# A change to a kernel

A Trainium2 kernel in raw Bass. Each change is traced through the code before it is run; then its result is given, and at the end why.

## The inputs

The reference program's inputs, by name, type and shape:

~~~text
x: float32 [8, 512, 256]
cond_1024: float32 [8, 256]
mask_BxS_bk1: bool [8, 512]
L0_cond_Wq: float32 [256, 256]
L0_cond_bq: float32 [256]
L0_cond_Wk: float32 [256, 256]
L0_cond_bk: float32 [256]
L0_cond_Wv: float32 [256, 256]
L0_cond_bv: float32 [256]
L0_cond_Wo: float32 [256, 256]
L0_cond_bo: float32 [256]
L0_cond_Wln1: float32 [256, 512]
L0_cond_bln1: float32 [512]
L0_cond_Wln2: float32 [256, 512]
L0_cond_bln2: float32 [512]
L0_cond_W1: float32 [256, 1024]
L0_cond_b1: float32 [1024]
L0_cond_W2: float32 [1024, 256]
L0_cond_b2: float32 [256]
L1_cond_W_mod: float32 [256, 1536]
L1_cond_b_mod: float32 [1536]
L1_cond_W_qkv: float32 [256, 3072]
L1_cond_W_out: float32 [1024, 256]
L1_cond_b_out: float32 [256]
L1_cond_W1: float32 [256, 1024]
L1_cond_b1: float32 [1024]
L1_cond_W2: float32 [1024, 256]
L1_cond_b2: float32 [256]
L2_cond_qkv_w: float32 [768, 256]
L2_cond_qkv_b: float32 [768]
L2_cond_proj_w: float32 [256, 256]
L2_cond_proj_b: float32 [256]
L2_cond_fc1_w: float32 [1024, 256]
L2_cond_fc1_b: float32 [1024]
L2_cond_fc2_w: float32 [256, 1024]
L2_cond_fc2_b: float32 [256]
L2_cond_ada_w: float32 [1536, 256]
L2_cond_ada_b: float32 [1536]
L3_cond_norm1_w: float32 [256]
L3_cond_norm1_b: float32 [256]
L3_cond_norm2_w: float32 [256]
L3_cond_norm2_b: float32 [256]
L3_cond_adaln1_W: float32 [256, 768]
L3_cond_adaln1_b: float32 [768]
L3_cond_adaln2_W: float32 [256, 768]
L3_cond_adaln2_b: float32 [768]
L3_cond_in_proj_W: float32 [256, 1024]
L3_cond_conv_w: float32 [512, 1, 4]
L3_cond_conv_b: float32 [512]
L3_cond_x_proj_W: float32 [512, 80]
L3_cond_dt_proj_W: float32 [16, 512]
L3_cond_dt_proj_b: float32 [512]
L3_cond_A_log: float32 [512, 32]
L3_cond_Dp: float32 [512]
L3_cond_out_proj_W: float32 [512, 256]
L3_cond_w1: float32 [256, 384]
L3_cond_w2: float32 [256, 384]
L3_cond_w3: float32 [384, 256]
~~~

## The kernel

This version passes the check below. Parts that the changes do not touch are left out, as marked.

~~~python
import concourse.bass as bass
from concourse import mybir
import math
from contextlib import ExitStack
from dataclasses import dataclass
FP32 = mybir.dt.float32
FP32R = mybir.dt.float32r
BF16 = mybir.dt.bfloat16
U8 = mybir.dt.uint8
ALU = mybir.AluOpType
ACT = mybir.ActivationFunctionType
AX = mybir.AxisListType
P = 128
B, T, D = 8, 512, 256
TT = T // P
DC = D // P
H = 16
GH = 4
NG = H // GH
MLP = 4 * D
MC = MLP // P
SPLIT = 3
Q_PART = (0, 0, 1, 1, 0, 2)
K_PART = (0, 1, 0, 1, 2, 0)
HD = 16
# ... lines 26 to 36 left out
HID = (int(2 / 3 * 2 * D) + 63) // 64 * 64
# ... lines 38 to 49 left out
    def at(self, name, n):
        return self.of[name], self.batch * self.each.get(name, 0) + n
BASE, END = 51744, 229344
# ... lines 53 to 68 left out
class First:
# ... lines 70 to 101 left out
    def transpose(self, nc, pe, ident, c, to):
        if c == 0:
            pe.wait_ge(*self.S.at("xn", TT))
        for t in range(TT):
            last = nc.tensor.transpose(to[:, t * P:(t + 1) * P], self.xn[:, t, c * P:(c + 1) * P], ident[:, :])
        last.then_inc(self.S["hT_filled"], 1)
    def modulate(self, nc, act, c, of):
        if c == 0:
            act.wait_ge(*self.S.at("cur_ahead", 1))
        act.wait_ge(*self.S.at("hT_filled", c + 1))
        nc.scalar.activation(self.hT[:, c, :], of, ACT.Identity, bias=self.cur[:, self.shift + c:self.shift + c + 1],
                             scale=self.cur[:, self.scale + c:self.scale + c + 1]).then_inc(self.S["hT"], 1)
# ... lines 114 to 120 left out
class Norm:
    def __init__(self, sb, S, ident, half, eps):
        self.S, self.ident, self.half, self.eps = S, ident, half, eps
        self.st = sb("ln_stats", [P, 2, TT, 6], FP32)
        self.mv = sb("ln_mean_var", [P, 2, TT, 2], FP32)
        self.ve = sb("ln_var_eps", [P, 2, TT], FP32)
        self.rs = sb("ln_rstd", [P, 2, TT], FP32)
        self.xn = sb("ln_xn", [P, TT, D], FP32)
# ... lines 129 to 132 left out
        S = self.S
# ... lines 134 to 139 left out
        S = self.S
# ... lines 141 to 147 left out
        S = self.S
# ... lines 149 to 154 left out
        S = self.S
# ... lines 156 to 161 left out
    def scalar(self, nc, act, n, banks, hT, cur, scale, shift):
        S = self.S
        for c in range(DC):
            act.wait_ge(*S.at("hT_filled", DC * n + c + 1))
            nc.scalar.activation(hT[:, c, :], banks[c], ACT.Identity, bias=cur[:, shift + c:shift + c + 1],
                                 scale=cur[:, scale + c:scale + c + 1]).then_inc(S["hT"], 1)
class NormAhead:
    def __init__(self, norm, consts, sb, hT, mod0, n_mod, scale, shift):
        self.norm, self.x, self.mod, self.hT = norm, consts["x"], consts["mod"], hT
        self.mod0, self.n_mod, self.scale, self.shift = mod0, n_mod, scale, shift
        self.cur = sb("cur_ahead", [P, n_mod], FP32)
# ... lines 173 to 179 left out
    def take_columns(self, nc, dve, b):
        nc.vector.tensor_copy(self.cur[:, :], self.mod[:, bass.ds(b, 1), self.mod0:self.mod0 + self.n_mod]
                              .rearrange("p b m -> p (b m)")).then_inc(self.norm.S["cur_ahead"], 1)
# ... lines 183 to 185 left out
    def scalar(self, nc, act, n, banks):
        act.wait_ge(self.norm.S["cur_ahead"], 1)
# ... lines 188 to 203 left out
class Gates:
    def __init__(self, nc, tag, sb, S, mod, columns):
        self.S, self.mod, self.columns = S, mod, columns
        self.rows = sb("gate_rows", [P, len(columns), D], FP32)
        self.dram = nc.dram_tensor(f"{tag}_gates_dram", (B, len(columns), D), FP32, kind="Internal").ap()
    def columns_out(self, sp):
        for k, column in enumerate(self.columns):
            for c in range(DC):
                sp.dma_start(self.dram[:, k, c * P:(c + 1) * P].rearrange("b p -> p b"),
                             self.mod[:, :, column + c],
                             allow_slow_non_contiguous=True).then_inc(self.S["gate_out"], 16)
    def rows_in(self, sp, b):
        if b == 0:
            sp.wait_ge(self.S["gate_out"], 16 * DC * len(self.columns))
        sp.dma_start(self.rows[:, :, :].rearrange("p k n -> p (k n)"),
                     self.dram[b].rearrange("k n -> (k n)").unsqueeze(0)
                     .broadcast_to([P, len(self.columns) * D])).then_inc(self.S["gate_rows"], 16)
def residual(nc, dve, S, banks, bias, gate, tmp, x_b, n, filled):
    steps = (bias is not None) + (gate is not None) + 1
    for k in range(2):
        done = 2 * steps * n + steps * k
# ... lines 225 to 228 left out
        for n_row, (row, op) in enumerate(rows):
            nc.vector.tensor_tensor(tmp[:, k, :, :], tmp[:, k, :, :] if n_row else y, over(row), op)\
                .then_inc(S["res"], 1)
            dve.wait_ge(*S.at("res", done + n_row + 1))
# ... lines 233 to 236 left out
def mlp_tensor(nc, pe, S, banks, hT, w1, w2, g, norm, ahead=None):
# ... lines 238 to 258 left out
def mlp_scalar(nc, act, S, banks, b1, g, func, ahead):
    for j in range(MC):
        act.wait_ge(*S.at("up_filled", j + 1))
        nc.scalar.activation(g[:, j, :], banks[2 + j % 4], func, bias=b1[:, j:j + 1]).then_inc(S["gelu"], 1)
        if j + 1 == AHEAD_AT:
            ahead()
class Modulation:
    FIRST, REST = range(0, MOD1), range(MOD1, MODS)
    def __init__(self, nc, consts, io, sb, banks):
        self.nc, self.io, self.c = nc, io, consts
        self.mod, self.ident, self.ones = consts["mod"], consts["ident"], consts["ones"]
# ... lines 270 to 282 left out
        self.done = 0
# ... lines 284 to 308 left out
    def constants(self, pool):
        nc, s_c = self.nc, self.s_consts
        nc.gpsimd.memset(self.ident[:, :], 0.0).then_inc(s_c, 1)
        pool.wait_ge(s_c, 1)
        nc.gpsimd.affine_select(out=self.ident[:, :], in_=self.ident[:, :], compare_op=ALU.not_equal, fill=1.0,
                                base=0, pattern=[[-1, P]], channel_multiplier=1).then_inc(s_c, 1)
        nc.gpsimd.memset(self.ones[:, :], 1.0).then_inc(s_c, 1)
# ... lines 316 to 320 left out
    def fill(self, pe, m):
# ... lines 322 to 336 left out
    def columns(self, dve, n, scales):
# ... lines 338 to 343 left out
        dve.wait_ge(self.s_steps, self.done)
        for col in scales:
            self.step(nc.vector.tensor_scalar(mod[:, :, col:col + DC], mod[:, :, col:col + DC], 1.0, None, ALU.add))
        dve.wait_ge(self.s_steps, self.done)
    def first_columns(self, dve):
        self.columns(dve, 0, [MOD0, MOD0 + 2 * DC])
    def rest_columns(self, dve):
# ... lines 351 to 358 left out
        dve.wait_ge(self.s_steps, self.done)
# ... lines 360 to 369 left out
def narrow_attention_layer(nc, consts, io, tag, mod0, eps, masked, pool_of, regions):
    ident, ones, mod = consts["ident"], consts["ones"], consts["mod"]
# ... lines 372 to 380 left out
    TILES = H * TT
    GT = GH * TT
    LEAD = 24
    LATER = TILES - LEAD
    SLOTS = 3 * GH
    CH = H // DC
    GATES_AT = TILES + 6
    SUMS_AT = LEAD + (NG - 1) * GT + 8
    SPREADS_AT = (SUMS_AT + 4, SUMS_AT + 6, SUMS_AT + 8)
    AHEAD_AT_UP = 7
    QK_BANKS, V_BANKS, UP_BANKS, EARLY_MAX_BANK = (7, 6, 0, 1), (2, 3), (4, 5, 2, 3), 4
    RES_STEPS = 3 if gated else 2
    STATS_AT, SCALED_AT, FILLED_AT = LEAD + 10, LEAD + 14, TILES + 2
# ... lines 394 to 398 left out
    if True:
        sb = Arena(nc, tag, regions)
        wq, wk, wv = (sb(f"w{n}", [P, DC, D], FP32) for n in "qkv")
        wo = sb("wo", [P, NG, D], FP32)
        w1 = sb("w1", [P, DC, MLP], FP32)
        w2 = sb("w2", [P, MC, D], FP32)
        bqk = sb("bqk", [P, 2 * DC], FP32)
        bv, bo, b2 = (sb(n, [P, D], FP32) for n in ("bv", "bo", "b2"))
        b1 = sb("b1", [P, MC], FP32)
        cur = sb("cur", [P, n_mod], FP32)
        qk = sb("qk", [P, 2 * DC, T], FP32)
        parts = sb("parts", [P, 2 * DC, SPLIT, T], BF16)
        qs = sb("q_stack", [k_all, H, T], BF16)
        ks = sb("k_stack", [k_all, H, T], BF16)
        va = sb("v_and_ones", [P, TT, H, 2 * HD], FP32)
        mx = sb("row_max", [P, NG, TT, GH], FP32)
        mrow = sb("max_rows", [GH, 2, T], BF16)
        probs = sb("probs", [P, SLOTS, T], FP32)
# ... lines 417 to 423 stand in the diff
        scratch = nc.dram_tensor(f"{tag}_parts_dram", (DC, 2, P, SPLIT, T), BF16, kind="Internal").ap()
        psum = consts["psum"]
        bank = [psum[:, n, :] for n in range(8)]
        RING0 = 4
        LATE_RING = (6, 0, 1)
        rows_slot = lambda gg: min(GT * (gg + 1) + 2, TILES - 1) - LEAD + gg
        late_slot = lambda n: n - LEAD + sum(n > GT * (gg + 1) + 2 for gg in range(1, NG))
# ... lines 431 to 439 stand in the diff
            "down_filled", "mlp_out", "mlp_res"], {
            "cur_ahead": 1, "stats": 2 * TT, "aggr": 2 * TT, "var_eps": 2, "rstd": 2, "xn": 2 * TT, "hT_filled": 2 * DC,
            "hT": 2 * DC, "cur": 1, "gate_rows": 16, "qk_filled": 2 * DC,
            "v_filled": 2, "qk": 2 * DC, "part1": 2 * DC, "rest": 2 * DC, "part2": 2 * DC, "part3": 2 * DC, "v": 2,
# ... lines 444 to 450 stand in the diff
        hT, hT_mlp = sb("hT", [P, DC, T], FP32), sb("hT_mlp", [P, DC, T], FP32)
        ahead = NormAhead(norm, consts, sb, hT, mod0, n_mod, scale1, shift1)
        gates = Gates(nc, tag, sb, S, mod, [mod0 + gate1, mod0 + gate2]) if gated else None
        LOADS, LATE = 6, 5 + GH
        def load(sp):
            for to, of in ((wq, "wq"), (wk, "wk"), (wv, "wv")):
                sp.dma_start(to[:, :, :], io[tag + of].rearrange("(c p) n -> p c n", p=P)).then_inc(S["load"], 16)
            sp.dma_start(bqk[:, 0:DC], io[tag + "bq"]).then_inc(S["load"], 16)
            sp.dma_start(bqk[:, DC:2 * DC], io[tag + "bk"]).then_inc(S["load"], 16)
            sp.dma_start(bv[:, :], io[tag + "bv"].unsqueeze(0).broadcast_to([P, D])).then_inc(S["load"], 16)
        def late_sync(sp):
            for to, of in ((w1, "w1"), (w2, "w2")):
                sp.dma_start(to[:, :, :], io[tag + of].rearrange("(c p) n -> p c n", p=P)).then_inc(S["late"], 16)
            for to, of in ((bo, "bo"), (b2, "b2")):
                sp.dma_start(to[:, :], io[tag + of].unsqueeze(0).broadcast_to([P, D])).then_inc(S["late"], 16)
            sp.dma_start(b1[:, :], io[tag + "b1"]).then_inc(S["late"], 16)
            if gated:
                gates.columns_out(sp)
            sp.wait_ge(*S.at("zeroed", 1))
            wo_v = io[tag + "wo"].rearrange("(g j d) n -> j d g n", j=GH, d=HD)
            for j in range(GH):
# ... lines 472 to 481 stand in the diff
        def parts_out(sp, m):
            sp.wait_ge(*S.at("part3", m + 1))
            sp.dma_start(scratch[m // 2, m % 2, :, :, :], parts[:, m, :, :]).then_inc(S[f"parts_out{m}"], 16)
        def stack_in(sp, c, which):
            stack, part = ((qs, Q_PART), (ks, K_PART))[which]
            sp.wait_ge(*S.at(f"parts_out{2 * c + which}", 16))
            for s, p_ in enumerate(part):
                of = scratch[c, which, :, p_, :].rearrange("(h d) t -> d h t", d=HD)
                sp.dma_start(stack[s * HD:(s + 1) * HD, c * CH:(c + 1) * CH, :], of).then_inc(S[f"stacks{c}"], 16)
        def max_rows_in(sp, gg, done):
            sp.wait_ge(*S.at("max_part2", done))
            for k in range(2):
                sp.dma_start(qs[k_max + k:k_max + k + 1, gg * GH:(gg + 1) * GH, :],
                             mrow[:, k, :]).then_inc(S["max_rows"], 16)
            sp.wait_ge(*S.at("max_rows", 32 * done))
# ... lines 497 to 513 left out
        def take_qk(dve, m, banks=QK_BANKS):
            if masked and m == 0:
                dve.wait_ge(*S.at("valid_in", 16))
            dve.wait_ge(*S.at("qk_filled", m + 1))
            c = m // 2
            b_col = bqk[:, (m % 2) * DC + c:(m % 2) * DC + c + 1]
            if masked and m % 2 == 0:
                nc.vector.scalar_tensor_tensor(qk[:, m, :], bank[banks[m]], b_col, pm[:, :],
                                               ALU.add, ALU.mult).then_inc(S["qk"], 1)
            else:
                nc.vector.tensor_scalar(qk[:, m, :], bank[banks[m]], b_col, None, ALU.add).then_inc(S["qk"], 1)
        def rest(dve, m):
            dve.wait_ge(*S.at("part1", m + 1))
            nc.vector.tensor_tensor(qk[:, m, :], qk[:, m, :], parts[:, m, 0, :], ALU.subtract).then_inc(S["rest"], 1)
        def part3(dve, m):
            dve.wait_ge(*S.at("part2", m + 1))
            nc.vector.tensor_tensor(parts[:, m, 2, :], qk[:, m, :], parts[:, m, 1, :],
                                    ALU.subtract).then_inc(S["part3"], 1)
        def take_v(dve, k, banks=V_BANKS):
            dve.wait_ge(*S.at("v_filled", k + 1))
# ... lines 534 to 538 left out
        def part1(act, m):
            act.wait_ge(*S.at("qk", m + 1))
            nc.scalar.activation(parts[:, m, 0, :], qk[:, m, :], ACT.Copy).then_inc(S["part1"], 1)
        def part2(act, m):
            act.wait_ge(*S.at("rest", m + 1))
            nc.scalar.activation(parts[:, m, 1, :], qk[:, m, :], ACT.Copy).then_inc(S["part2"], 1)
        def project_qk(pe, m, banks=QK_BANKS):
# ... lines 546 to 549 left out
            last.then_inc(S["qk_filled"], 1)
        def project_v(pe, k, banks=V_BANKS):
# ... lines 552 to 556 left out
            last.then_inc(S["v_filled"], 1)
        def take_max(dve, n, done):
            dve.wait_ge(*S.at("max_filled", done))
            h, t = n // TT, n % TT
            nc.vector.tensor_reduce(mx[:, h // GH, t, h % GH:h % GH + 1], max_bank(n), AX.X,
                                    ALU.max).then_inc(S["max_taken"], 1)
        def make_max_rows(dve, of, done):
            dve.wait_ge(*S.at("maxT_filled", done))
            if done > 1 or S.batch:
                dve.wait_ge(*S.at("max_rows", 32 * (done - 1)))
            nc.vector.tensor_scalar(mrow[:, 0, :], of[0:GH, :], -1.0, None, ALU.mult).then_inc(S["max_part1"], 1)
            dve.wait_ge(*S.at("max_part1", done))
# ... lines 569 to 574 left out
        def early_scores(pe, n, done):
            if n >= RING0:
                pe.wait_ge(*S.at("max_taken", done + n - RING0 + 1))
# ... lines 578 to 586 left out
        def first_sync(sp):
            valid_sync(sp, 0)
            for row in range(k_max, k_all):
                sp.dma_start(ks[row:row + 1, :, :],
                             io["ones16"].unsqueeze(1).broadcast_to([1, H, T])).then_inc(S["ones_in"], 16)
            qkv_sync(sp, 0)
            sp.wait_ge(*S.at("ones_in", 16 * (k_all - k_max)))
            max_rows_in(sp, 0, 1)
        def first_gpsimd(pool):
            nc.gpsimd.memset(va[:, :, :, HD:2 * HD], 1.0).then_inc(S["ones"], 1)
        def second_gpsimd(pool):
            norm.gpsimd(nc, pool, 1)
        def first_tensor_project(pe):
            pe.wait_ge(*S.at("load", 16 * LOADS))
# ... lines 601 to 603 left out
        def first_tensor_norm(pe):
            project_qk(pe, 2, FIRST_QK_BANKS)
            project_qk(pe, 3, FIRST_QK_BANKS)
            for k in range(2):
                pe.wait_ge(*S.at("qk", k + 1))
                project_v(pe, k, FIRST_V_BANKS)
        def second_tensor(pe):
            pe.wait_ge(*S.at("qk", 2 * DC))
# ... lines 612 to 617 left out
        def first_tensor_end(pe):
            pe.wait_ge(*S.at("max_taken", GT))
            max_transposes(pe, 0, bank[EARLY_MAX_BANK])
        def first_vector_stats(dve):
            dve.wait_ge(*S.at("load", 16 * LOADS))
# ... lines 623 to 655 left out
        def second_scalar(act):
            act.wait_ge(*S.at("cur_ahead", 2))
# ... lines 658 to 669 left out
        def alone(setup):
            with nc.Block() as block:
# ... lines 672 to 708 left out
                def _(pe):
# ... lines 710 to 715 left out
                    rest = iter(setup.REST)
# ... lines 717 to 729 left out
        def mlp_residual(pool, x_b):
            over = lambda row: row.unsqueeze(1).broadcast_to([P, 2, D])
            for k in range(2):
                done = RES_STEPS * k - 2 * RES_STEPS
                half, x_half = tmp[:, k, :, :], x_b[:, 2 * k:2 * k + 2, :]
                pool.wait_ge(*S.at("mlp_out", k - 1))
                nc.gpsimd.tensor_tensor(half, half, over(b2[:, :]), ALU.add).then_inc(S["mlp_res"], 1)
                pool.wait_ge(*S.at("mlp_res", done + 1))
                if gated:
                    nc.gpsimd.tensor_tensor(half, half, over(gates.rows[:, 1, :]), ALU.mult).then_inc(S["mlp_res"], 1)
                    pool.wait_ge(*S.at("mlp_res", done + 2))
                nc.gpsimd.tensor_tensor(x_half, x_half, half, ALU.add).then_inc(S["mlp_res"], 1)
        def sync_batch(sp, b, F):
# ... lines 743 to 745 left out
            if F:
                F.load(sp)
            if more:
                valid_sync(sp, b + 1)
            for gg in range(1, NG):
# ... lines 751 to 755 left out
            if more:
                qkv_sync(sp, b + 1)
                max_rows_in(sp, 0, NG)
            if F:
                sp.wait_ge(*S.at("oT", NG))
                F.sync(sp)
        def gpsimd_batch(pool, b, F):
# ... lines 763 to 767 left out
            if F:
                F.gpsimd_begin(pool)
                F.rstd(pool)
                pool.wait_ge(*S.at("oT", NG))
                F.gpsimd_heads(pool)
            norm.gpsimd(nc, pool, 0)
            if more2:
                norm.gpsimd(nc, pool, 1)
            if F:
                F.gpsimd(pool)
                F.gpsimd_second(pool)
        def vector_batch(dve, b, F):
            more, more2, x_b = about(b)
            def normalise(gg):
                dve.wait_ge(*S.at("oT", gg + 1))
# ... lines 783 to 790 stand in the diff
                    .then_inc(S["rec_rep"], 1)
            for n in range(LEAD, TILES + GT):
                if n < TILES:
                    take_max(dve, n, n - LEAD + 1)
                if n == CUR_AT:
                    nc.vector.tensor_copy(cur[:, :], mod[:, b, mod0:mod0 + n_mod]).then_inc(S["cur"], 1)
                if n % GT == 3 and n > LEAD:
                    make_max_rows(dve, slot_bank(rows_slot(n // GT - 1)), n // GT - 1)
                if F and n == STATS_AT:
# ... lines 800 to 815 stand in the diff
            if gated:
                dve.wait_ge(*S.at("gate_rows", 16))
            if S.batch:
                dve.wait_ge(*S.at("mlp_res", 0))
            residual(nc, dve, S, [psum[:, 2:4, 0:D], psum[:, 4:6, 0:D]], bo[:, :],
                     gates.rows[:, 0, :] if gated else None, tmp, x_b, 0, "y_filled")
            norm.stats(nc, dve, x_b, 0)
            if more:
                take_qk(dve, 1)
                rest(dve, 0)
            if F:
                F.vector_stats(dve)
# ... lines 828 to 832 left out
            if more:
                rest(dve, 1)
# ... lines 835 to 838 left out
                rest(dve, 2)
                rest(dve, 3)
# ... lines 841 to 846 left out
            if more:
                for n in range(LEAD):
                    take_max(dve, n, LATER + n + 1)
                    if n == FIRST_ROWS_AT:
                        make_max_rows(dve, bank[EARLY_MAX_BANK], NG)
            if b + 1 >= JOINED:
                residual(nc, dve, S, bank[6:8], b2[:, :], gates.rows[:, 1, :] if gated else None, tmp, x_b, 1,
# ... lines 854 to 856 left out
        def scalar_batch(act, b, F):
            more, more2, x_b = about(b)
            def head_out(gg):
                act.wait_ge(*S.at("av", TT * (gg + 1)))
                nc.scalar.activation(oT[:, gg, :], bank[7], ACT.Copy).then_inc(S["oT"], 1)
            for n in range(0, TILES, 2):
                act.wait_ge(*S.at("st_filled", n // 2 + 1))
                if n >= SLOTS:
                    act.wait_ge(*S.at("av", (n - SLOTS) // GH + 1))
                nc.scalar.activation(probs[:, n % SLOTS:n % SLOTS + 2, :], pair(n), ACT.Exp,
                                     scale=float(HD) ** -0.5).then_inc(S["exp"], 1)
# ... lines 868 to 878 left out
            act.wait_ge(*S.at("cur", 1))
# ... lines 880 to 886 left out
            for j in range(MC):
# ... lines 888 to 893 left out
                nc.scalar.activation(g[:, j, :], bank[UP_BANKS[j % 4]],
                                     ACT.Gelu_apprx_tanh if masked else ACT.Gelu,
                                     bias=b1[:, j:j + 1]).then_inc(S["gelu"], 1)
# ... lines 897 to 907 left out
        def tensor_batch(pe, b, F):
            more, more2, x_b = about(b)
            def slot_free(pe, slot):
                of = slot - len(LATE_RING)
                rows = sum(rows_slot(gg) < of for gg in range(1, NG))
                if rows + 1 < NG and rows_slot(rows + 1) == of:
                    pe.wait_ge(*S.at("max_part2", rows + 1))
                elif of >= 0 or S.batch:
                    pe.wait_ge(*S.at("max_taken", of - rows + 1))
# ... lines 917 to 921 left out
            def max_rows(gg):
                pe.wait_ge(*S.at("max_taken", GT * (gg + 1) - LEAD))
                slot_free(pe, rows_slot(gg))
                max_transposes(pe, gg, slot_bank(rows_slot(gg)))
            def scores_T(n):
                if n % GT == 0 and (n or S.batch):
                    pe.wait_ge(*S.at("max_rows", 32 * (n // GT)))
                if n >= 4:
                    pe.wait_ge(*S.at("exp", n // 2 - 1))
                for i in range(2):
                    gg, k, j = n // GT, n // GH % TT, n % GH + i
                    last = nc.tensor.matmul(pair(n)[:, i, :], ks[0:k_all, gg * GH + j, k * P:(k + 1) * P],
                                            qs[0:k_all, gg * GH + j, :], start=True, stop=True)
                last.then_inc(S["st_filled"], 1)
            def values(q):
                gg, k = q // TT, q % TT
                if k == 0 and gg:
                    pe.wait_ge(*S.at("oT", gg))
                if q == 0 and S.batch:
                    pe.wait_ge(*S.at("mlp_out", 0))
                pe.wait_ge(*S.at("exp", 2 * (q + 1)))
                for j in range(GH):
                    last = nc.tensor.matmul(bank[7][2 * HD * j:2 * HD * (j + 1), :],
# ... lines 945 to 964 stand in the diff
                last.then_inc(S["head_filled"], 1)
            def project_out(t, groups):
                for gg in groups:
                    last = nc.tensor.matmul(psum[:, 2 + t, 0:D], oT[:, gg, t * P:(t + 1) * P], wo[:, gg, :],
                                            start=(gg == 0), stop=(gg == NG - 1))
                return last
            for n in range(LEAD, TILES + GT + LEAD):
                if n < TILES:
                    late_scores(n)
                if n % GT == 2 and LEAD < n < TILES + GT:
                    max_rows(n // GT - 1)
                m = n - LEAD - 1
                if m >= 0 and m % 2 == 0 and m < TILES:
                    scores_T(m)
                if F and n == FILLED_AT:
                    pe.wait_ge(*S.at("max_taken", LATER))
# ... lines 981 to 992 stand in the diff
                        values(q)
            pe.wait_ge(*S.at("exp", TILES // 2))
            pe.wait_ge(*S.at("oT_norm", NG - 1))
            if b == 0:
# ... lines 997 to 1003 stand in the diff
            if more:
                project_qk(pe, 0)
            pe.wait_ge(*S.at("oT_norm", NG))
            for t in range(TT):
                last = project_out(t, (NG - 1,))
                if t % 2:
                    last.then_inc(S["y_filled"], 1)
            if more:
                for m in range(1, 2 * DC):
                    project_qk(pe, m)
                pe.wait_ge(*S.at("res", 1))
                project_v(pe, 0)
# ... lines 1016 to 1023 left out
            for j in range(MC):
# ... lines 1025 to 1029 left out
                for c in range(DC):
                    last = nc.tensor.matmul(bank[UP_BANKS[j % 4]], w1[:, c, j * P:(j + 1) * P],
                                            hT_mlp[:, c, :], start=(c == 0), stop=(c == DC - 1))
                last.then_inc(S["up_filled"], 1)
                if j + 1 == MC and more2:
                    pe.wait_ge(*S.at("qk", 2 * DC))
# ... lines 1036 to 1041 left out
            if more:
                pe.wait_ge(*S.at("qk", 2 * DC))
            early = 0
            for t in range(TT):
                for j in range(MC):
                    last = nc.tensor.matmul(bank[6 + t // 2][:, (t % 2) * D:(t % 2 + 1) * D],
                                            g[:, j, t * P:(t + 1) * P], w2[:, j, :],
# ... lines 1049 to 1051 left out
                    if t and more:
# ... lines 1053 to 1057 left out
                        if early == FIRST_ROWS_AT:
                            pe.wait_ge(*S.at("max_taken", LATER + GT))
# ... lines 1060 to 1096 left out
def wide_attention_layer(nc, consts, io, tag, mod0, eps, pool_of, regions):
    ident, ones, mod, x = consts["ident"], consts["ones"], consts["mod"], consts["x"]
    shift1, scale1, gate1, shift2, scale2, gate2 = (k * DC for k in range(6))
    n_mod = 6 * DC
    PAIRS = H // 2
    UNITS = PAIRS * TT
    LEAD = 2
    EARLY = UNITS - LEAD
    RING = 4
    SLOTS = 4
# ... lines 1107 to 1113 left out
    RES_STEPS = 3
    if True:
        sb = Arena(nc, tag, regions)
        wq, wk, wv = (sb(f"w{n}", [P, DC, INNER1], FP32) for n in "qkv")
        wo = sb("wo", [P, PAIRS, D], FP32)
        w1 = sb("w1", [P, DC, MLP], FP32)
        w2 = sb("w2", [P, MC, D], FP32)
        bo, b2 = (sb(n, [P, D], FP32) for n in ("bo", "b2"))
        b1 = sb("b1", [P, MC], FP32)
        cur = sb("cur", [P, n_mod], FP32)
        qT, kT = sb("qT", [P, RING, T], FP32), sb("kT", [P, RING, T], FP32)
        v = sb("v", [P, RING // 2, TT, 2 * P], FP32)
        neg_max, sums, rec = (sb(n, [P, SLOTS, 2], FP32) for n in ("neg_max", "sums", "rec"))
        probs = sb("probs", [P, SLOTS, 2, T], FP32)
        probs_T = sb("probs_T", [P, 2, 2, TT, T], FP32)
        oT = sb("oT", [P, PAIRS, T], FP32)
        g = sb("g", [P, MC, T], FP32)
        tmp = sb("res_tmp", [P, 2, 2, D], FP32)
        psum = consts["psum"]
        bank = [psum[:, n, :] for n in range(8)]
        S = Semaphores(pool_of, LN_SEMS + [
            "load", "late", "cur", "gate_out", "gate_rows", "proj_filled", "proj", "st_filled", "neg_max", "exp", "rec",
            "normed", "tr_filled0", "tr_filled1", "probs_T0", "probs_T1", "av", "oT", "y_filled", "res", "up_filled",
            "gelu", "down_filled"], {
            "cur_ahead": 1, "stats": 2 * TT, "aggr": 2 * TT, "var_eps": 2, "rstd": 2, "xn": 2 * TT, "hT_filled": 2 * DC,
            "hT": 2 * DC, "cur": 1, "gate_rows": 16, "proj_filled": PROJ, "proj": PROJ,
# ... lines 1140 to 1143 left out
        hT, hT_mlp = sb("hT", [P, DC, T], FP32), sb("hT_mlp", [P, DC, T], FP32)
# ... lines 1145 to 1149 left out
        def load(sp):
            for to, of in ((wq, "wq"), (wk, "wk"), (wv, "wv")):
                sp.dma_start(to[:, :, :], io[tag + of].rearrange("(c p) n -> p c n", p=P)).then_inc(S["load"], 16)
        def late_sync(sp):
            for to, of in ((wo, "wo"), (w1, "w1"), (w2, "w2")):
                sp.dma_start(to[:, :, :], io[tag + of].rearrange("(c p) n -> p c n", p=P)).then_inc(S["late"], 16)
            for to, of in ((bo, "bo"), (b2, "b2")):
                sp.dma_start(to[:, :], io[tag + of].unsqueeze(0).broadcast_to([P, D])).then_inc(S["late"], 16)
            sp.dma_start(b1[:, :], io[tag + "b1"]).then_inc(S["late"], 16)
# ... lines 1159 to 1192 left out
        def exponential(u):
            for j in range(2):
                nc.scalar.activation(probs[:, u % SLOTS, j, :], bank[QK + 2 * (u % 2) + j], ACT.Exp,
                                     bias=neg_max[:, u % SLOTS, j:j + 1],
                                     accum_out=sums[:, u % SLOTS, j:j + 1]).then_inc(S["exp"], 1)
        def reciprocal(u):
            nc.vector.reciprocal(rec[:, u % SLOTS, :], sums[:, u % SLOTS, :]).then_inc(S["rec"], 1)
# ... lines 1200 to 1204 left out
        def first_tensor_project(pe):
            pe.wait_ge(*S.at("load", 16 * 3))
# ... lines 1207 to 1215 left out
        def first_vector_down(dve):
# ... lines 1217 to 1219 left out
            for u in range(LEAD):
                dve.wait_ge(*S.at("exp", 2 * (u + 1)))
# ... lines 1222 to 1230 left out
        def first_gpsimd(pool):
            for u in range(LEAD):
                pool.wait_ge(*S.at("rec", u + 1))
# ... lines 1234 to 1245 left out
        def sync_batch(sp, b, F):
# ... lines 1247 to 1253 left out
            if F:
                sp.wait_ge(*S.at("proj", IN_LOOP))
                F.load(sp)
                sp.wait_ge(*S.at("oT", PAIRS))
                F.sync(sp)
        def gpsimd_batch(pool, b, F):
            more, n_mlp, x_b = about(b)
            for i in range(EARLY):
# ... lines 1262 to 1265 left out
                pool.wait_ge(*S.at("rec", i + 1))
                normalise(i + LEAD)
            norm.gpsimd(nc, pool, n_mlp)
            if more:
                for i in range(EARLY, UNITS):
                    pool.wait_ge(*S.at("rec", i + 1))
                    normalise(i - EARLY)
            if F:
                pool.wait_ge(*S.at("oT", PAIRS))
# ... lines 1275 to 1277 left out
        def vector_batch(dve, b, F):
            more, n_mlp, x_b = about(b)
            nc.vector.tensor_copy(cur[:, :], mod[:, bass.ds(b, 1), mod0:mod0 + n_mod]
                                  .rearrange("p b m -> p (b m)")).then_inc(S["cur"], 1)
# ... lines 1282 to 1284 left out
            def sums_inverted(i):
                dve.wait_ge(*S.at("exp", 2 * (i + 1)))
# ... lines 1287 to 1306 left out
            dve.wait_ge(*S.at("gate_rows", 16))
# ... lines 1308 to 1323 left out
        def scalar_batch(act, b, F):
            more, n_mlp, x_b = about(b)
            def heads_out(pair):
                act.wait_ge(*S.at("av", pair + 1))
                nc.scalar.activation(oT[:, pair, :], bank[PV], ACT.Copy).then_inc(S["oT"], 1)
# ... lines 1329 to 1334 left out
            for u in range(UNITS):
# ... lines 1336 to 1348 left out
                if u in AHEAD_AT_UNIT and more:
                    c = AHEAD_AT_UNIT.index(u)
                    act.wait_ge(*S.at("cur_ahead", 1))
                    act.wait_ge(*S.at("hT_filled", c + 1))
                    nc.scalar.activation(hT[:, c, :], bank[PROJ_BANK], ACT.Identity,
                                         bias=ahead.cur[:, shift1 + c:shift1 + c + 1],
                                         scale=ahead.cur[:, scale1 + c:scale1 + c + 1]).then_inc(S["hT"], 1)
# ... lines 1356 to 1362 left out
            act.wait_ge(*S.at("cur", 1))
# ... lines 1364 to 1368 left out
            for j in range(MC):
# ... lines 1370 to 1372 left out
                nc.scalar.activation(g[:, j, :], bank[UP_BANKS[j % 4]], ACT.Gelu,
                                     bias=b1[:, j:j + 1]).then_inc(S["gelu"], 1)
# ... lines 1375 to 1381 left out
        def tensor_batch(pe, b, F):
# ... lines 1383 to 1393 left out
            def values(pair, k):
                if k == 0:
# ... lines 1396 to 1399 left out
                    if pair:
                        pe.wait_ge(*S.at("oT", pair))
# ... lines 1402 to 1404 left out
                if k == TT - 1:
                    last.then_inc(S["av"], 1)
# ... lines 1407 to 1411 left out
            for u in range(UNITS):
                pair, t = u // TT, u % TT
                if u < EARLY:
                    if u >= LEAD or S.batch:
                        pe.wait_ge(*S.at("exp", 2 * (u - LEAD + 1)))
# ... lines 1417 to 1448 left out
            pe.wait_ge(*S.at("oT", PAIRS - 2))
            if b == 0:
                pe.wait_ge(*S.at("late", 16 * 6))
# ... lines 1452 to 1459 left out
            pe.wait_ge(*S.at("oT", PAIRS))
# ... lines 1461 to 1545 left out
def mamba_layer(nc, consts, io, tag, mod0, eps, store, pool_of, regions):
    ident, ones, mod, x = consts["ident"], consts["ones"], consts["mod"], consts["x"]
# ... lines 1548 to 1555 left out
    RES_STEPS = 2
# ... lines 1557 to 1573 left out
    if True:
        sb = Arena(nc, tag, regions)
# ... lines 1576 to 1579 left out
        w1, w2 = sb("w1", [P, DC, HID], FP32), sb("w2", [P, DC, HID], FP32)
# ... lines 1581 to 1585 left out
        cur = sb("cur", [P, n_mod], FP32)
# ... lines 1587 to 1593 left out
        S = Semaphores(pool_of, LN_SEMS + [
            "zeroed", "load", "load_a", "a_neg", "gather", "late", "cur", "gate_out", "gate_rows", "pads", "in_filled", "in_taken", "tap0", "taps", "xs",
            "dc_filled", "dc", "bT_filled", "bT", "c_out", "dt_filled", "dt", "y_first", "y_init", "dtx",
            "dtxT_filled", "dtxT", "zero", "c_rep", "dtxB", "dtxB_pool", "decay", "bx_filled", "scan",
            "hc", "hc_last", "norm_bias", "mlp_add", "y_sum", "combine", "gated", "y_filled", "res", "up_filled", "silu", "prod",
            "down_filled"], {
# ... lines 1600 to 1611 left out
        bank = [psum[:, n, :] for n in range(8)]
# ... lines 1613 to 1621 left out
        hT = sb("hT", [P, DC, T], FP32)
# ... lines 1623 to 1625 left out
        hT_mlp = sb("hT_mlp", [P, DC, T], FP32)
        tmp = sb("res_tmp", [P, 2, 2, D], FP32)
# ... lines 1628 to 1641 left out
        def load(sp):
# ... lines 1643 to 1736 left out
        def between_vector(dve, x_end, nxt, combine_last):
# ... lines 1738 to 1748 left out
            if end:
                dve.wait_ge(*S.at("gate_rows", 16))
# ... lines 1751 to 1783 left out
        def between_scalar(act, end, begin, nxt):
            if begin and end:
                ahead.scalar(nc, act, 0, bank[0:DC])
                act.wait_ge(*S.at("cur", 1))
# ... lines 1788 to 1790 left out
            elif end:
                act.wait_ge(*S.at("cur", 1))
# ... lines 1793 to 1981 left out
        def first_tensor_project(pe):
            pe.wait_ge(*S.at("load", 16 * LOADS))
# ... lines 1984 to 2062 left out
        def vector_batch(dve, b):
# ... lines 2064 to 2086 left out
            for i in range(UNITS):
# ... lines 2088 to 2096 left out
                if i == RESIDUAL_AFTER[1]:
                    nc.vector.tensor_copy(cur[:, :], mod[:, b, mod0:mod0 + n_mod]).then_inc(S["cur"], 1)
# ... lines 2099 to 2148 left out
        def tensor_batch(pe, b):
            begin, x_of_b = about(b)
            def fill(i):
# ... lines 2152 to 2190 left out
            if b == 0:
                pe.wait_ge(*S.at("late", 16 * 4))
# ... lines 2193 to 2249 left out
    "l3_dtw": lambda a: a["L3_cond_dt_proj_W"], "l3_dtb": lambda a: _columns(a["L3_cond_dt_proj_b"]),
    "l3_alog": lambda a: _by_group(a["L3_cond_A_log"]), "l3_dp": lambda a: _columns(a["L3_cond_Dp"]),
    "l3_wout": lambda a: a["L3_cond_out_proj_W"], "l3_w1": lambda a: a["L3_cond_w1"],
    "l3_w2": lambda a: a["L3_cond_w2"], "l3_w3": lambda a: a["L3_cond_w3"],
}
def _columns(v):
    return v.reshape(-1, P).T
def _by_group(a_log):
    a = a_log.reshape(IC, 2, HB, NS // NJ, NJ)
    return a.transpose(4, 2, 3, 0, 1).reshape(P, NS // NJ * IC * 2)
def _join(axis, *arrays):
    import numpy as np
    return np.concatenate(arrays, axis=axis)
# ... lines 2263 to 2269 stand in the diff
    (81472, 81536, "neg_max sums"),
    (81536, 97920, "wq wk"),
    (97920, 102016, "ln_xn"),
    (102016, 211424, "qT kT v probs probs_T oT g gate_rows rec"),
    (211424, 215520, "hT"),
    (215520, 219648, "hT_mlp"),
    (219648, 229344, "wv ln_stats ln_mean_var ln_var_eps ln_rstd cur_ahead cur bo"),
]
REGIONS2 = [
    (51744, 81440, "w1 w2 wo rec_rep bo"),
    (81536, 93824, "wq wk wv hT bqk bv cur_ahead"),
    (93824, 97920, "ln_xn"),
    (97920, 102016, "res_tmp"),
    (102016, 118400, "parts hT_mlp"),
    (118400, 126592, "oT"),
# ... lines 2285 to 2291 stand in the diff
    (51744, 81440, "silu_z y w1 w2 w3 wout"),
    (81440, 81536, "conv_w conv_b"),
    (81536, 93824, "win xproj dtw"),
    (93824, 126592, "dt_rep"),
    (126592, 147104, "c_rep h"),
    (126592, 142976, "xs"),
    (147136, 159424, "decay"),
    (147136, 159424, "x_padded"),
    (159424, 180128, "dtx_T b_T gate_rows a_neg gather dtb dp cur mid_stats mid_mean_var mid_var_eps mid_rstd mid_bias"),
    (180128, 196512, "hc"),
    (180128, 196512, "dt"),
    (196544, 229312, "dtx_B"),
    (196544, 212928, "hT_mlp res_tmp hid"),
    (212928, 219648, "dt_and_c gate_diag"),
    (219648, 227840, "ln_xn hT"),
    (228224, 228608, "ln_stats ln_mean_var ln_var_eps ln_rstd cur_ahead"),
]
def program(nc, io, out):
    for name, dt, rows in (("valid", FP32, B), ("valid16", BF16, B), ("bar16", BF16, B), ("ones16", BF16, 1)):
        io[name] = nc.dram_tensor(f"{name}_dram", (rows, T), dt, kind="Internal").ap()
    with ExitStack() as ctx:
        sb = lambda n, s, d: ctx.enter_context(nc.sbuf_tensor(n, s, d))
        consts = {"x": sb("x_sb", [P, B, TT, D], FP32), "ident": sb("ident", [P, P], FP32),
                  "ones": sb("ones", [P, P], FP32), "mod": sb("mod", [P, B, MODS], FP32),
# ... lines 2316 to 2318 left out
        consts["psum"] = ctx.enter_context(nc.psum_tensor("psum", [P, 8, T], FP32))
        first0, alone0, body0 = narrow_attention_layer(nc, consts, io, "l0_", MOD0, 1e-5, False, pools[0], REGIONS0)
# ... lines 2321 to 2352 left out
~~~

## The check

Each version is built for the chip and then run in the instruction-level simulator with its race detector on. The run must end, and the outputs must be finite and agree with the reference within bounds. A version can fail by a data race, a semaphore race, a deadlock, NaN or inf, wrong values, a read of memory that it has not written, or a refusal by the build. The simulator fills memory that was never written with NaN and refuses most reads of bytes that still belong to an earlier tile. The race detector takes semaphore waits and drains, with what follows from them, as order. Queue order serves between TensorE's matmuls and transposes, except in the row-tile case below; on another engine it does not order a compute instruction's write after an earlier compute instruction's read, whatever the distance. It also counts as data races, when nothing orders them, two engines on one PSUM bank and 32-partition quadrant, reads included; two matmuls from different row tiles of one tiling mode into one bank and quadrant; and two Pool instructions in which different Q7 cores both read or both write the same 16 partitions, the cores being counted from each operand's start partition. A wait on an engine's compute instruction covers its earlier compute instructions. Most reads of SBUF or PSUM bytes last written under another tensor's name are refused, padding included.

## Change 1, to the kernel above

~~~diff
--- before.py
+++ after.py
@@ -417,7 +417,6 @@
         oT = sb("oT", [P, NG, T], FP32)
         rec = sb("rec", [P, NG, TT, GH], FP32)
         rec_rep = sb("rec_rep", [P, NG, TT, GH, 2 * HD], FP32)
-        sel_sum = sb("sel_sum", [P, GH], FP32)
         g = sb("g", [P, MC, T], FP32)
         tmp = sb("res_tmp", [P, 2, 2, D], FP32)
         pm = sb("q_valid", [P, T], FP32) if masked else None
@@ -431,9 +430,10 @@
         slot_bank = lambda slot: bank[LATE_RING[slot % len(LATE_RING)]]
         max_bank = lambda n: bank[n % RING0] if n < LEAD else slot_bank(late_slot(n))
         pair = lambda n: psum[:, 4 - 2 * (n // 2 % 2):6 - 2 * (n // 2 % 2), :]
-        sum_cols = lambda gg: bank[6][:, gg * TT * GH:(gg + 1) * TT * GH]
+        SUM_BANKS = (6, 0, 1, 6)
+        sum_cols = lambda gg: bank[SUM_BANKS[gg]].rearrange("p (t j r) -> p t j r", t=TT, r=2 * HD)[:, :, :, HD]
         S = Semaphores(pool_of, LN_SEMS + [
-            "load", "ones", "ones_in", "zeroed", "sel", "late", "cur", "gate_out", "gate_rows", "qk_filled", "v_filled", "qk", "part1", "rest", "part2",
+            "load", "ones", "ones_in", "zeroed", "late", "cur", "gate_out", "gate_rows", "qk_filled", "v_filled", "qk", "part1", "rest", "part2",
             "part3", "v", "parts_out0", "parts_out1", "parts_out2", "parts_out3", "stacks0", "stacks1", "valid_in",
             "mask_in", "max_filled", "max_taken", "maxT_filled", "max_part1", "max_part2", "max_rows", "st_filled",
             "exp", "av", "oT", "sum_filled", "rec", "rec_rep", "head_filled", "oT_norm", "y_filled", "res", "up_filled", "gelu",
@@ -444,7 +444,7 @@
             "parts_out0": 16, "parts_out1": 16, "parts_out2": 16, "parts_out3": 16, "stacks0": 16 * 2 * len(Q_PART),
             "stacks1": 16 * 2 * len(Q_PART), "valid_in": 16, "mask_in": 32, "max_filled": TILES, "max_taken": TILES,
             "maxT_filled": NG, "max_part1": NG, "max_part2": NG, "max_rows": 32 * NG, "st_filled": TILES // 2,
-            "exp": TILES // 2, "av": TT * NG, "oT": NG, "sum_filled": 2, "rec": 2, "rec_rep": 2, "head_filled": NG,
+            "exp": TILES // 2, "av": TT * NG, "oT": NG, "sum_filled": NG, "rec": NG, "rec_rep": 2, "head_filled": NG,
             "oT_norm": NG, "y_filled": 2, "res": 2 * RES_STEPS, "up_filled": MC, "gelu": MC, "down_filled": 2,
             "mlp_out": 2, "mlp_res": 2 * RES_STEPS})
         norm = Norm(sb, S, ident, consts["half"], eps)
@@ -472,10 +472,6 @@
                 sp.dma_start(wo[j * 2 * HD:j * 2 * HD + HD, :, :], wo_v[j]).then_inc(S["late"], 16)
         def late_gpsimd(pool):
             nc.gpsimd.memset(wo[:, :, :], 0.0).then_inc(S["zeroed"], 1)
-            nc.gpsimd.memset(sel_sum[:, :], 0.0).then_inc(S["sel"], 1)
-            pool.wait_ge(*S.at("sel", 1))
-            nc.gpsimd.affine_select(out=sel_sum[:, :], in_=sel_sum[:, :], compare_op=ALU.not_equal, fill=1.0,
-                                    base=-HD, pattern=[[-2 * HD, GH]], channel_multiplier=1).then_inc(S["sel"], 1)
         def valid_sync(sp, b):
             if masked:
                 sp.dma_start(pm[:, :], io["valid"][bass.ds(b, 1), :].broadcast_to([P, T])).then_inc(S["valid_in"], 16)
@@ -783,8 +779,11 @@
                 dve.wait_ge(*S.at("head_filled", gg + 1))
                 nc.vector.tensor_tensor(oT[:, gg, :], oT[:, gg, :], bank[gg % 2],
                                         ALU.mult).then_inc(S["oT_norm"], 1)
-            def spread_rec(groups, done):
-                dve.wait_ge(*S.at("rec", done))
+            def invert_sums(gg):
+                dve.wait_ge(*S.at("sum_filled", gg + 1))
+                nc.vector.reciprocal(rec[:, gg, :, :], sum_cols(gg)).then_inc(S["rec"], 1)
+            def spread_rec(groups):
+                dve.wait_ge(*S.at("rec", groups.stop))
                 nc.vector.tensor_copy(rec_rep[:, groups, :, :, :].rearrange("p g t j r -> p (g t j) r"),
                                       rec[:, groups, :, :].rearrange("p g t j -> p (g t j)").unsqueeze(2)
                                       .broadcast_to([P, (groups.stop - groups.start) * TT * GH, 2 * HD]))\
@@ -800,16 +799,13 @@
                     F.stats(dve)
                 if F and n == SCALED_AT:
                     F.scaled(dve)
-            dve.wait_ge(*S.at("sum_filled", 1))
-            nc.vector.reciprocal(rec[:, 0:NG - 1, :, :].rearrange("p g t j -> p (g t j)"),
-                                 bank[6][:, 0:(NG - 1) * TT * GH]).then_inc(S["rec"], 1)
-            spread_rec(slice(0, NG - 1), 1)
+            for gg in range(NG - 1):
+                invert_sums(gg)
+            spread_rec(slice(0, NG - 1))
             for gg in range(NG - 1):
                 normalise(gg)
-            dve.wait_ge(*S.at("sum_filled", 2))
-            nc.vector.reciprocal(rec[:, NG - 1, :, :].rearrange("p t j -> p (t j)"),
-                                 sum_cols(NG - 1)).then_inc(S["rec"], 1)
-            spread_rec(slice(NG - 1, NG), 2)
+            invert_sums(NG - 1)
+            spread_rec(slice(NG - 1, NG))
             normalise(NG - 1)
             if more:
                 take_qk(dve, 0)
@@ -945,20 +941,16 @@
                                             va[:, k, gg * GH + j, :], probs[:, (GH * q + j) % SLOTS, :],
                                             start=(k == 0), stop=(k == TT - 1))
                 last.then_inc(S["av"], 1)
-            def sums(groups):
-                pe.wait_ge(*S.at("oT", groups[-1] + 1))
-                for gg in groups:
-                    for t in range(TT):
-                        last = nc.tensor.matmul(sum_cols(gg)[:, t * GH:(t + 1) * GH],
-                                                oT[:, gg, t * P:(t + 1) * P], sel_sum[:, :],
-                                                start=True, stop=True)
+            def sums(gg):
+                pe.wait_ge(*S.at("oT", gg + 1))
+                for t in range(TT):
+                    last = nc.tensor.transpose(bank[SUM_BANKS[gg]][:, t * P:(t + 1) * P], oT[:, gg, t * P:(t + 1) * P],
+                                               ident[:, :])
                 last.then_inc(S["sum_filled"], 1)
             def spread(gg):
                 pe.wait_ge(*S.at("rec_rep", 1 if gg < NG - 1 else 2))
                 if gg >= 2:
                     pe.wait_ge(*S.at("oT_norm", gg - 1))
-                else:
-                    pe.wait_ge(*S.at("max_taken", LATER))
                 for t in range(TT):
                     rows = rec_rep[:, gg, t, :, :].rearrange("p j r -> p (j r)")
                     last = nc.tensor.transpose(bank[gg % 2][:, t * P:(t + 1) * P], rows, ident[:, :])
@@ -981,12 +973,12 @@
                     F.transposes(nc, pe, ident, bank[0:DC])
                 if n == SUMS_AT:
                     pe.wait_ge(*S.at("max_part2", NG - 1))
-                    if b == 0:
-                        pe.wait_ge(*S.at("sel", 2))
-                    sums(range(NG - 1))
+                    pe.wait_ge(*S.at("max_taken", LATER))
+                    if F:
+                        pe.wait_ge(*F.S.at("hT", DC))
+                    for gg in range(NG - 1):
+                        sums(gg)
                 if n in SPREADS_AT:
-                    if F and n == SPREADS_AT[0]:
-                        pe.wait_ge(*F.S.at("hT", DC))
                     spread(SPREADS_AT.index(n))
                 if m > 2 * GH and m % (2 * GH) == 3 and m < TILES + GH:
                     for q in (m // GH - 2, m // GH - 1):
@@ -997,7 +989,7 @@
                 pe.wait_ge(*S.at("late", 16 * LATE))
             project_out(0, range(NG - 1))
             pe.wait_ge(*S.at("rec", 1))
-            sums((NG - 1,))
+            sums(NG - 1)
             for t in range(1, TT):
                 project_out(t, range(NG - 1))
             spread(NG - 1)
@@ -2263,7 +2255,7 @@
 LAYERS = 4
 BODY_SEMS = 60
 REGIONS0 = [(BASE, END, "wq wk wv wo w1 w2 bqk bv bo b2 b1 cur qk parts q_stack k_stack v_and_ones row_max max_rows probs oT "
-                        "rec rec_rep sel_sum g res_tmp ln_stats ln_mean_var ln_var_eps ln_rstd ln_xn hT hT_mlp cur_ahead")]
+                        "rec rec_rep g res_tmp ln_stats ln_mean_var ln_var_eps ln_rstd ln_xn hT hT_mlp cur_ahead")]
 REGIONS_SETUP = [(145280, 202912, "mod_w mod_bias mod_norm_w mod_norm_b mod_cT mod_silu_cT mask_u8 mask_f32 mask_bf16 mask_bar ones_bf16")]
 REGIONS1 = [
     (51744, 81472, "wo w1 w2 b2 b1 res_tmp"),
@@ -2285,7 +2277,7 @@
     (126592, 169856, "q_stack k_stack v_and_ones row_max max_rows"),
     (169856, 211424, "probs g"),
     (211424, 213472, "q_valid"),
-    (213472, 219648, "ln_stats ln_mean_var ln_var_eps ln_rstd cur gate_diag gate_rows b2 b1 sel_sum rec"),
+    (213472, 219648, "ln_stats ln_mean_var ln_var_eps ln_rstd cur gate_diag gate_rows b2 b1 rec"),
     (219648, 227840, "qk"),
 ]
 REGIONS3 = [
~~~

### Trace

1. Inventory, in diff order.
 - `sel_sum` (16 bytes per partition) leaves the layer body.
 - `SUM_BANKS = (6, 0, 1, 6)`; `sum_cols(gg)` becomes a strided view of a whole bank.
 - Semaphore "sel" leaves the list; "sum_filled" and "rec" go from 2 to NG = 4 per batch.
 - `late_gpsimd` loses its memset, wait and affine_select.
 - DVE: `invert_sums(gg)` does one reciprocal per group; `spread_rec` waits for `rec` at `groups.stop`.
 - PE: `sums(gg)` does four transposes into a full bank; `spread` loses `max_taken` LATER.
 - At SUMS_AT the waits are `max_part2`, `max_taken` LATER and, with F, `F.S` hT.
 - After the loop, `sums(NG - 1)`.
 - `sel_sum` leaves the name lists of REGIONS0 and REGIONS2.

2. Is the new view legal and does it hold the sums? 512 = 4·4·32, so index HD gives shape [P, 4, 4] at columns 128t + 32j + 16. The output `rec[:, gg, :, :]` is [P, 4, 4]. Transposing `oT[:, gg, tP:(t+1)P]` puts oT row 32j+16 in column 128t+32j+16. That row comes from `va[..., HD:2*HD]`, set to 1.0, so it is the sum. The old selector had base -HD and step -2·HD: the same row. Input and identity are FP32, and VectorE may read PSUM at fp32 alignment. Values agree.

3. Is bank 6 free at n = SUMS_AT = 24+48+8 = 80? `rows_slot(3)` = 63-24+3 = 42, and 42 % 3 = 0 gives bank 6. Its reader is `make_max_rows` number 3, covered by `max_part2` NG-1 = 3. `late_slot(63)` = 41 (bank 1), slot 40 is bank 0 and slot 39 is bank 6; all are covered by `max_taken` LATER = 40. Free.

4. Banks 0 and 1 also take `F.transposes(..., bank[0:DC])` at n = 66, read by ACT. The moved wait `F.S.at("hT", DC)` now precedes the writes, so that conflict is closed.

5. Can the earlier F wait deadlock? At n = 80, m = 55 and the last `scores_T` was m = 54, giving st_filled 28. ACT can run through its exp at n = 54. Previously the wait came at n = 84, after m = 58. The position of F's modulate in ACT's loop is in unprinted lines 868 to 878, so this cannot be decided here.

6. Does sums(2) find oT 3? `values` runs at m = 11, 19, 27, 35, 43, 51, giving q up to 11 before m = 55. Group 2 is complete, and the old code also waited for oT 3 here.

7. DVE against PE on the sum banks. PE fills 6, 0, 1 with sum_filled 1, 2, 3, and DVE reads each after its own count. `spread(0)` writes bank 0 after rec_rep 1, which follows DVE's `rec` 3, so both banks 0 and 1 have been read. `spread(2)` waits for oT_norm 1 and `spread(3)` for oT_norm 2. `sums(3)` reuses bank 6 after `rec` 1, which is exactly group 0's reciprocal. `project_qk(1)` writes bank 6 after oT_norm NG, past rec 4. Counts per batch are 4 and 4, matching the table.

8. oT in place: `normalise(0..2)` follows DVE's wait for sum_filled 3, and `normalise(3)` follows 4. The rewrite of `rec` next batch follows sum_filled, which PE raises after having waited for rec_rep 2. Closed.

9. The removed `sel` waits guarded only the removed affine_select and the removed matmul. `zeroed` is still raised by the wo memset.

10. Address layout of REGIONS0: one run, BASE = 51744. Does removing `sel_sum` move something with a neighbour? In bytes: wq wk wv 6144 → 57888; wo → 61984; w1 → 70176; w2 → 78368; bqk 16. Arena's rounding is not printed. With rounding to 32: 78400; bv bo b2 → 81472; b1 → 81504; cur (ungated, 4·DC = 8 columns inferred from `first_columns`) → 81536; qk → 89728; parts → 102016; q_stack → 118400; k_stack → 134784; v_and_ones → 142976; row_max → 143232; max_rows → 145280. That is exactly where REGIONS_SETUP starts, which supports the rounding.

11. Continue, before the change: probs → 169856; oT → 178048; rec → 178304; rec_rep → 186496; sel_sum 32 → 186528; g → 202912, exactly REGIONS_SETUP's end. res_tmp → 207008; ln_stats 192, mean_var 64, var_eps 32, rstd 32 → 207328; ln_xn → 211424; hT → 215520; hT_mlp → 219616; cur_ahead → 219648. Old layer-0 hT lay at 211424..215520, exactly REGIONS1's `(211424, 215520, "hT")`.

12. After the change everything behind rec_rep drops 32 bytes. res_tmp starts at 202880, 32 bytes inside the setup range. `residual` writes tmp in full from `y` before reading it, and that first happens in a batch. No printed line shows a setup buffer live there, so this overlap finds no failure.

13. Layer-0 hT is now 211392..215488 and hT_mlp 215488..219584. Layer 1's hT stays at 211424..215520, so 215488..215520 belongs to both layer-0 hT_mlp (chunk 0, tokens 0..7) and layer-1 hT (chunk 1, tokens 504..511). Are they live together?

14. In the batch run with F, PE fills F's transposes at n = 66 and waits for `F.S` hT at n = 80, so layer 1's hT is complete then. The same batch's MLP comes later: `norm.scalar`-style writes fill hT_mlp, and the up matmuls read `hT_mlp[:, c, :]`. The write of hT_mlp chunk 0 therefore lands over the last 32 bytes of layer 1's finished hT.

15. Does layer 1 read those bytes afterwards? The wide layer has PAIRS = 8 but RING = 4 slots in qT and kT, and `sp.wait_ge(*S.at("proj", IN_LOOP))` shows projections running inside its batch loop. Batch 0 of layer 1 must still project later pairs from hT, long after layer 0's MLP. Projecting keys reads all 512 tokens. Those bytes were last written under layer 0's hT_mlp, so the read is refused; unchecked, it would give wrong q, k, v for eight tokens.

16. Could it be a race first? Early layer-1 projections on PE may run beside ACT's hT_mlp write; their place is in unprinted lines 1016 to 1023 and 1207 to 1215. A PE read unordered with that write would be a data race. That is possible; the in-loop read follows on every schedule.

17. REGIONS2: `ln_stats`, `ln_mean_var`, `ln_var_eps`, `ln_rstd` and `gate_rows`, allocated after the removed `sel_sum`, drop 32 bytes inside their own region. Harmless.

18. Weighing: the PSUM and semaphore rewrite holds, apart from the unseen modulate position. The layout shift gives layer-0 hT_mlp and layer-1 hT 32 shared bytes while the latter is live. The forecast is a refused read of bytes held by another tensor, with a race on the same bytes as runner-up. The reservation is that Arena's rounding and the wiring of F are unprinted and inferred from four exact address matches.

Verdict before the run: it reads memory that it has not written, or goes out of bounds (chance of passing: 14 in 100).

### Result

The version read memory that it had not written, or went out of bounds.

~~~text
RuntimeError: Attempt to read data for sbuf tensor l1__hT_108 (id: 70) accessed memory that's potentially conflicting with
  - l0__hT_mlp_80 (line 65, 
~~~

## Trying a fix

Step 13 found it: removing `sel_sum` moves `hT_mlp` to 215488, so `l0__hT_mlp_80` covers the last 32 bytes of `l1__hT_108` (id 70), which ends at 215520. The message is cut after "line 65". The tensors from `g` on need their old addresses.

~~~diff
--- before.py
+++ after.py
@@ -2255,6 +2255,9 @@
 LAYERS = 4
 BODY_SEMS = 60
-REGIONS0 = [(BASE, END, "wq wk wv wo w1 w2 bqk bv bo b2 b1 cur qk parts q_stack k_stack v_and_ones row_max max_rows probs oT "
-                        "rec rec_rep g res_tmp ln_stats ln_mean_var ln_var_eps ln_rstd ln_xn hT hT_mlp cur_ahead")]
+REGIONS0 = [
+    (BASE, 186528, "wq wk wv wo w1 w2 bqk bv bo b2 b1 cur qk parts q_stack k_stack v_and_ones row_max max_rows probs oT "
+                   "rec rec_rep"),
+    (186528, END, "g res_tmp ln_stats ln_mean_var ln_var_eps ln_rstd ln_xn hT hT_mlp cur_ahead"),
+]
 REGIONS_SETUP = [(145280, 202912, "mod_w mod_bias mod_norm_w mod_norm_b mod_cT mod_silu_cT mask_u8 mask_f32 mask_bf16 mask_bar ones_bf16")]
 REGIONS1 = [
~~~

The second region puts `g` at 186528, `res_tmp` at 202912, `hT` at 211424 and `hT_mlp` at 215520, clear of layer 1's `hT`. The first region ends 32 bytes after `rec_rep`; other lists also leave slack. Remaining risks are the unprinted `Arena`, the shifted tensors of REGIONS2, and a deadlock or PSUM race from the earlier wait on `F.S.at("hT", DC)`, which this fault could have hidden. Chance of passing: 80 in 100.

The patched version passed the check.

The run confirms that the layout cures the fault; the patched version was not run on a chip. `Arena`'s rule stays a guess. "`hT` at 211424 and `hT_mlp` at 215520, clear of layer 1's `hT`" is true of `hT_mlp` alone: layer 0's `hT` fills that range exactly. Not every tensor from `g` on needed its old address: for the reported overlap only `hT_mlp` had to move, with `cur_ahead` behind it. In REGIONS2 several tensors are shifted: `ln_stats`, `ln_mean_var`, `ln_var_eps`, `ln_rstd` and `gate_rows`. Given up are the 32 bytes that `sel_sum` freed. No other printed place needs mending.

## Why change 1 failed

The check's own rule decides: most reads of bytes last written under another tensor's name are refused. Before the change an address protected these bytes, not a wait: layer 0's `hT_mlp` began where `(211424, 215520, "hT")` in REGIONS1 ends. The packed list of REGIONS0 held that address only while the rounded sizes before it added up to the same total. By the code, a chip would project eight overwritten tokens and give wrong values (not run).

The trace in hindsight. The forecast before the run was right. Step 13 decided it, with steps 10 and 11 supplying the sums.

Steps 10 and 11 inferred Arena's rounding and an eight-column `cur`; the message supports the resulting overlap. Steps 14 and 15 rested on unprinted lines for the `hT_mlp` writes and the in-loop projections, and the exact reading instruction stays unnamed.

Step 5's doubt about a deadlock from the earlier F wait is settled for this check: the patched version keeps that wait and passes. The race raised as possible in step 16 was not reported, and the repair removes the shared bytes. The patched version also keeps the transposed sums of steps 2 to 8, and the REGIONS2 list of step 17 as the change left it.

To carry over. When a buffer is dropped from a list packed in order, recompute the address of every later buffer and compare it with every range outside the list whose use can overlap that buffer's in time.
